# A change to a kernel

A Trainium2 kernel in Tile for eight cores. Each change is traced through the code before it is run; then its result is given, and at the end why.

## The reference

~~~python
import numpy as np
import jax
import jax.numpy as jnp
def _softmax(x, axis=-1):
    return jax.nn.softmax(x, axis=axis)
def _gelu(x):
    return jax.nn.gelu(x, approximate=True)
def _silu(x):
    return jax.nn.silu(x)
def _sigmoid(x):
    return jax.nn.sigmoid(x)
def _layernorm(x, axis=-1, eps=1e-05):
    m = jnp.mean(x, axis=axis, keepdims=True)
    v = jnp.var(x, axis=axis, keepdims=True)
    return (x - m) / jnp.sqrt(v + eps)
def _scatter_add(tgt, idx, src, axis=0):
    return tgt.at[idx].add(src)
def _segment_sum(src, seg, n):
    return jax.ops.segment_sum(src, seg, n)
kernel_name = 'mk_prb_d1_jaxref_r8_9a3f7e'
def setup_float32(seed: int=0):
    np.random.seed(seed)
    _w = jnp.asarray
    def _L0_attn_setup():
        import jax, jax.numpy as jnp
        import numpy as np
        B, S, E, H = (4, 256, 128, 16)
        D = E // H
        def _split_heads(x):
            b, s, _ = x.shape
            return x.reshape(b, s, H, D).transpose(0, 2, 1, 3)
        key = jax.random.key(0)
        ks = jax.random.split(key, 6)
        scale = 1.0 / np.sqrt(E)
        return {'inputs': jax.random.normal(ks[0], (B, S, E), dtype=jnp.float32), 'Wq': jax.random.normal(ks[1], (E, E), dtype=jnp.float32) * scale, 'bq': jnp.zeros((E,), dtype=jnp.float32), 'Wk': jax.random.normal(ks[2], (E, E), dtype=jnp.float32) * scale, 'bk': jnp.zeros((E,), dtype=jnp.float32), 'Wv': jax.random.normal(ks[3], (E, E), dtype=jnp.float32) * scale, 'bv': jnp.zeros((E,), dtype=jnp.float32), 'Wo': jax.random.normal(ks[4], (E, E), dtype=jnp.float32) * scale, 'bo': jnp.zeros((E,), dtype=jnp.float32)}
    _L0_attn_in = _L0_attn_setup()
    def _L0_ffn_setup():
        import jax, jax.numpy as jnp
        import numpy as np
        TOP_K = 2
        key = jax.random.key(0)
        k0, k1, k2, k3, k4 = jax.random.split(key, 5)
        B, S, D, H, E = (4, 256, 128, 256, 8)
        x = jax.random.normal(k0, (B, S, D), dtype=jnp.float32)
        router_w = jax.random.normal(k1, (E, D), dtype=jnp.float32) * D ** (-0.5)
        w_gate = jax.random.normal(k2, (E, D, H), dtype=jnp.float32) * D ** (-0.5)
        w_up = jax.random.normal(k3, (E, D, H), dtype=jnp.float32) * D ** (-0.5)
        w_down = jax.random.normal(k4, (E, H, D), dtype=jnp.float32) * H ** (-0.5)
        return {'x': x, 'router_w': router_w, 'w_gate': w_gate, 'w_up': w_up, 'w_down': w_down}
    _L0_ffn_in = _L0_ffn_setup()
    _d = {'L0_attn_inputs': _L0_attn_in['inputs'], 'L0_attn_Wq': _L0_attn_in['Wq'], 'L0_attn_bq': _L0_attn_in['bq'], 'L0_attn_Wk': _L0_attn_in['Wk'], 'L0_attn_bk': _L0_attn_in['bk'], 'L0_attn_Wv': _L0_attn_in['Wv'], 'L0_attn_bv': _L0_attn_in['bv'], 'L0_attn_Wo': _L0_attn_in['Wo'], 'L0_attn_bo': _L0_attn_in['bo'], 'L0_ffn_router_w': _L0_ffn_in['router_w'], 'L0_ffn_w_gate': _L0_ffn_in['w_gate'], 'L0_ffn_w_up': _L0_ffn_in['w_up'], 'L0_ffn_w_down': _L0_ffn_in['w_down']}
    _x0 = _d['L0_attn_inputs']
    _d['L0_attn_inputs'] = jax.random.normal(jax.random.fold_in(jax.random.key(0), 1), (4, 1024, 128), dtype=_x0.dtype)
    del _x0
    return _d
def reference_float32(L0_attn_inputs, L0_attn_Wq, L0_attn_bq, L0_attn_Wk, L0_attn_bk, L0_attn_Wv, L0_attn_bv, L0_attn_Wo, L0_attn_bo, L0_ffn_router_w, L0_ffn_w_gate, L0_ffn_w_up, L0_ffn_w_down):
    def _L0_attn_ref(inputs, Wq, bq, Wk, bk, Wv, bv, Wo, bo):
        import jax, jax.numpy as jnp
        import numpy as np
        B, S, E, H = (4, 256, 128, 16)
        D = E // H
        def _split_heads(x):
            b, s, _ = x.shape
            return x.reshape(b, s, H, D).transpose(0, 2, 1, 3)
        q = _split_heads(inputs @ Wq + bq)
        k = _split_heads(inputs @ Wk + bk)
        v = _split_heads(inputs @ Wv + bv)
        inv_sqrt_d = jnp.float32(1.0) / jnp.sqrt(jnp.float32(D))
        scores = jnp.einsum('bhqd,bhkd->bhqk', q, k) * inv_sqrt_d
        weights = jax.nn.softmax(scores, axis=-1)
        attn = jnp.einsum('bhqk,bhkd->bhqd', weights, v)
        attn = attn.transpose(0, 2, 1, 3).reshape(inputs.shape[0], -1, E)
        return attn @ Wo + bo
    def _L0_ffn_ref(x, router_w, w_gate, w_up, w_down):
        import jax, jax.numpy as jnp
        import numpy as np
        TOP_K = 2
        B, S, D = x.shape
        E = router_w.shape[0]
        xt = x.reshape(-1, D)
        logits = xt @ router_w.T
        topk_vals, topk_idx = jax.lax.top_k(logits, TOP_K)
        g = jax.nn.sigmoid(topk_vals)
        g = g / (g.sum(axis=-1, keepdims=True) + 1e-10)
        out = jnp.zeros_like(xt)
        for e in range(E):
            ge = jnp.sum(jnp.where(topk_idx == e, g, jnp.zeros_like(g)), axis=-1)
            h = jax.nn.silu(xt @ w_gate[e]) * (xt @ w_up[e])
            out = out + ge[:, None] * (h @ w_down[e])
        return out.reshape(B, S, D)
    x = L0_attn_inputs
    xn = _layernorm(x, axis=-1)
    x = x + _L0_attn_ref(xn, L0_attn_Wq, L0_attn_bq, L0_attn_Wk, L0_attn_bk, L0_attn_Wv, L0_attn_bv, L0_attn_Wo, L0_attn_bo) + _L0_ffn_ref(xn, L0_ffn_router_w, L0_ffn_w_gate, L0_ffn_w_up, L0_ffn_w_down)
    return x
_drawn_inputs = setup_float32
def setup_float32(seed=0):
    import zlib
    import numpy as np
    out = dict(_drawn_inputs(seed))
    spreads = {'L0_attn_bq': (0.0, 0.8),
     'L0_attn_bk': (0.0, 0.8),
     'L0_attn_bv': (0.0, 0.1),
     'L0_attn_bo': (0.0, 0.1)}
    factors = {}
    for name, (base, spread) in spreads.items():
        noise = np.random.default_rng([zlib.crc32(name.encode()), seed]).standard_normal(out[name].shape)
        drawn = base * np.exp(spread * noise) if base else spread * noise
        out[name] = jnp.asarray(drawn.astype(out[name].dtype))
    for name, factor in factors.items():
        out[name] = (out[name] * factor).astype(out[name].dtype)
    return out
def setup_inputs():
    return {k: jnp.asarray(v).astype(jnp.bfloat16) for k, v in setup_float32(0).items()}
def reference(**inputs):
    out = reference_float32(**{k: v.astype(jnp.float32) for k, v in inputs.items()})
    return jax.tree.map(lambda v: v.astype(jnp.bfloat16), out)
~~~

## The kernel

This version passes the check below. Lines that stand in the diff are not repeated here, as marked.

~~~python
import concourse.bass as bass
from concourse import mybir
from concourse.libnrt import (
    PhysicalAddress,
    get_dma_mask_from_physical,
    logical_to_physical_core_id,
)
F32 = mybir.dt.float32
BF16 = mybir.dt.bfloat16
I32 = mybir.dt.int32
ALU = mybir.AluOpType
ACT = mybir.ActivationFunctionType
AX = mybir.AxisListType
SAFE_SCORE = 70.0
def input_shard_spec():
    return {"L0_attn_inputs": (("core_a", "core_b"), None, None)}
def kernel(tc, ins, outs):
    nc = tc.nc
    out = outs[0]
    x_in = ins["L0_attn_inputs"]
    Wq, Wk, Wv, Wo = (ins["L0_attn_" + n] for n in ("Wq", "Wk", "Wv", "Wo"))
    bq, bk, bv, bo = (ins["L0_attn_" + n] for n in ("bq", "bk", "bv", "bo"))
    rw, wg, wu, wd = (ins["L0_ffn_" + n] for n in ("router_w", "w_gate", "w_up", "w_down"))
    PE, DVE, POOL, SP, ACTE = (
        mybir.EngineType.PE,
        mybir.EngineType.DVE,
        mybir.EngineType.Pool,
        mybir.EngineType.SP,
        mybir.EngineType.Activation,
    )
# ... lines 31 to 40 stand in the diff
        x_sb = cp.tile([128, 2, 4, 128], BF16, name="x_sb")
        xv = x_in[0].rearrange("(h p j) d -> h p j d", h=2, p=128, j=4)
        nc.sync.dma_start(out=x_sb[:, 0], in_=xv[0])
        nc.sync.dma_start(out=x_sb[:, 1], in_=xv[1])
# ... lines 45 to 53 stand in the diff
        nc.sync.dma_start(out=wvo[:, 0], in_=Wv[:, :])
# ... lines 55 to 77 stand in the diff
        ident = cp.tile([128, 128], BF16, name="ident")
        nc.gpsimd.memset(ident[:], 1.0)
        nc.gpsimd.affine_select(
# ... lines 81 to 95 stand in the diff
            out=blk[:], in_=blk[:], compare_op=ALU.is_ge, fill=0.0,
            base=0, pattern=[[-8, 16]], channel_multiplier=1,
        )
        nc.gpsimd.affine_select(
# ... lines 100 to 107 stand in the diff
        for i in range(8):
            nc.vector.bn_stats(out=stats[:, i], in_=x_sb[:, i // 4, i % 4])
        for i in range(8):
# ... lines 111 to 213 stand in the diff
                nc.tensor.matmul(
                    w[:, j * 128 : (j + 1) * 128], lhsT=xnT[:, h, j * 128 : (j + 1) * 128], rhs=wvo[:, 0],
                    start=True, stop=True,
                )
            nc.vector.tensor_tensor(
                out=vext[:, 4 * h : 4 * h + 4, :, 0:8],
                in0=w[:].rearrange("p (b h d) -> p b h d", h=16, d=8),
                in1=bvo_bc[:, 0].rearrange("p (h d) -> p h d", d=8).unsqueeze(1).to_broadcast([128, 4, 16, 8]),
                op=ALU.add,
            )
        xm = cp.tile([128, 4, 128], BF16, name="xm")
        mr = cp.tile([128, 2, 4], F32, name="mr")
        xmT = cp.tile([128, 4, 128], BF16, name="xmT")
        rwT = cp.tile([128, 8], BF16, name="rwT")
# ... lines 228 to 238 stand in the diff
            mvv = mv[:].rearrange("p (h j) s -> p h j s", h=2)
# ... lines 240 to 248 stand in the diff
            for j in range(4):
                nc.tensor.transpose(tr[:, j], xm[:, j], ident[:])
            nc.tensor.transpose(tr[:, 4, 0:8], rw_sb[:], ident[0:8, 0:8])
            nc.vector.tensor_copy(out=xmT[:], in_=tr[:, 0:4])
            nc.vector.tensor_copy(out=rwT[:], in_=tr[:, 4, 0:8])
        def logits():
            w = pw.tile([128, 5, 8], F32, name="w", tag="w")
            for j in range(4):
                nc.tensor.matmul(w[:, j], lhsT=xmT[:, j], rhs=rwT[:], start=True, stop=True)
            nc.tensor.matmul(w[:, 4], lhsT=ones[:, 0:128], rhs=rwT[:], start=True, stop=True)
            nc.vector.tensor_copy(out=lgc[:], in_=w[:])
            nc.gpsimd.tensor_tensor(
                out=mw[:], in0=mr[:, 0].unsqueeze(2).to_broadcast([128, 4, 8]),
                in1=lgc[:, 4].unsqueeze(1).to_broadcast([128, 4, 8]), op=ALU.mult,
            )
            nc.gpsimd.tensor_tensor(out=lg[:], in0=lgc[:, 0:4], in1=mw[:], op=ALU.subtract)
            nc.gpsimd.tensor_tensor(
                out=lg[:], in0=lg[:], in1=mr[:, 1].unsqueeze(2).to_broadcast([128, 4, 8]), op=ALU.mult
            )
        def top2():
            for j in range(4):
                nc.vector.max(out=mx8[:, j], in_=lg[:, j])
            nc.vector.memset(mx8[:, :, 2:8], 3.0e38)
            for j in range(4):
                nc.vector.match_replace(out=rep[:, j], in_to_replace=mx8[:, j], in_values=lg[:, j], imm_value=-3.0e38)
            nc.vector.tensor_tensor(out=sel[:], in0=rep[:], in1=lg[:], op=ALU.not_equal)
            nc.scalar.activation(th[:], lg[:], ACT.Tanh, scale=0.5)
            nc.gpsimd.tensor_scalar(out=th[:], in0=th[:], scalar1=1.0, scalar2=0.5, op0=ALU.add, op1=ALU.mult)
            nc.gpsimd.tensor_tensor(out=th[:], in0=th[:], in1=sel[:], op=ALU.mult)
        def gates():
            nc.vector.reduce_sum(out=gs[:], in_=th[:], axis=AX.X)
            nc.vector.tensor_scalar_add(gs[:], gs[:], 1e-10)
            nc.vector.reciprocal(gs[:], gs[:])
            nc.vector.tensor_scalar(out=gs[:], in0=gs[:], scalar1=0.5, scalar2=None, op0=ALU.mult)
# ... lines 283 to 403 stand in the diff
                    o_ps[hf] = po.tile([128, 2, 16, 9], F32, name="o_ps", tag="o")
                for b in range(2):
# ... lines 406 to 412 stand in the diff
                        )
                        fresh = False
        def norm(hf):
            o = o_ps[hf]
            rl = hpool.tile([128, 2, 16, 1], F32, name="rl")
            nc.vector.reciprocal(rl[:], o[:, :, :, 8:9])
            nc.vector.tensor_tensor(
# ... lines 420 to 438 stand in the diff
        ov = out[:].rearrange("b (h p j) d -> p (b h) (j d)", h=2, p=128, j=4)
        def gather(cc, hf):
            mine = outb[:, 2 * hf : 2 * hf + 2].rearrange("p j d -> p (j d)")
            nc.sync.dma_start(out=ov[:, 0, hf * 256 : (hf + 1) * 256], in_=mine)
            for arm in tc.SwitchCoreId([POOL], n=128):
                base = arm.logical - arm.logical % 8
                phys = [logical_to_physical_core_id(base + k, arm.node_id_4) % 128 for k in range(8)]
                masks = [get_dma_mask_from_physical(phys[k], phys[0]) for k in range(8)]
                r = arm.logical % 8
                if r == 0:
                    if hf == 0:
                        cc.wait_entry_barrier(synchronizes=[recv[:]])
                    cc.wait_inc(cc.sems[hf], sum(m.bit_count() for m in masks[1:]), acquire=[recv[:, hf]])
                else:
                    to = PhysicalAddress.from_phys(phys[0], node_id=arm.node_id_4)
                    cc.remote_dma(
                        recv[:, hf, r], mine,
# ... lines 456 to 489 stand in the diff
~~~

## The check

Each version is built for the chip and then run in the instruction-level simulator with its race detector on. The run must end, and the outputs must be finite and agree with the reference within bounds. A version can fail by a data race, a semaphore race, a deadlock, NaN or inf, wrong values, a read of memory that it has not written, or a refusal by the build. The simulator fills memory that was never written with NaN and refuses most reads of bytes that still belong to an earlier tile. Tile gives a tile its slot at its first write; tiles of one tag take their slots in the order in which the code first writes them, while other ready work may be reordered; a deadlock over slots is found when the kernel is built. The race detector takes semaphore waits and drains, with what follows from them, as order. Queue order serves between TensorE's matmuls and transposes, except in the row-tile case below; on another engine it does not order a compute instruction's write after an earlier compute instruction's read, whatever the distance. It also counts as data races, when nothing orders them, two engines on one PSUM bank and 32-partition quadrant, reads included; two matmuls from different row tiles of one tiling mode into one bank and quadrant; and two Pool instructions in which different Q7 cores both read or both write the same 16 partitions, the cores being counted from each operand's start partition. A wait on an engine's compute instruction covers its earlier compute instructions. Most reads of SBUF or PSUM bytes last written under another tensor's name are refused, padding included.

## Change 1, to the kernel above

~~~diff
--- before.py
+++ after.py
@@ -31,10 +31,10 @@
     INV = 1.0 / (8.0**0.5)
     with (
         tc.sbuf_pool(name="const", bufs=1) as cp,
-        tc.sbuf_pool(name="pp", bufs=5) as ppool,
+        tc.sbuf_pool(name="pp", bufs=6) as ppool,
         tc.sbuf_pool(name="hp", bufs=3) as hpool,
-        tc.psum_pool(name="ps", bufs=2) as ps,
-        tc.psum_pool(name="pw", bufs=2) as pw,
+        tc.psum_pool(name="ps", bufs=3) as ps,
+        tc.psum_pool(name="pw", bufs=1) as pw,
         tc.psum_pool(name="po", bufs=1) as po,
         tc.manual_schedule(engines={PE, DVE, ACTE, SP}),
     ):
@@ -45,9 +45,9 @@
         wqk = cp.tile([128, 2, 128], BF16, name="wqk")
         nc.sync.dma_start(out=wqk[:, 0], in_=Wq[:, :])
         nc.sync.dma_start(out=wqk[:, 1], in_=Wk[:, :])
-        brow = cp.tile([1, 2, 128], BF16, name="brow")
-        nc.gpsimd.dma_start(out=brow[:, 0], in_=bq[:].unsqueeze(0))
-        nc.gpsimd.dma_start(out=brow[:, 1], in_=bk[:].unsqueeze(0))
+        bqk = cp.tile([128, 2], BF16, name="bqk")
+        nc.scalar.dma_start(out=bqk[:, 0:1], in_=bq[:].unsqueeze(1))
+        nc.scalar.dma_start(out=bqk[:, 1:2], in_=bk[:].unsqueeze(1))
         wg_sb = cp.tile([128, 8, 256], BF16, name="wg_sb")
         nc.sync.dma_start(out=wg_sb[:, 0:2], in_=wg[0:2].rearrange("e d h -> d e h"))
         wvo = cp.tile([128, 2, 128], BF16, name="wvo")
@@ -55,23 +55,10 @@
         bvo_bc = cp.tile([128, 2, 128], BF16, name="bvo_bc")
         nc.sync.dma_start(out=bvo_bc[:, 0], in_=bv[:].unsqueeze(0).to_broadcast([128, 128]))
         rw_sb = cp.tile([8, 128], BF16, name="rw_sb")
-        nc.gpsimd.dma_start(out=rw_sb[:], in_=rw[:, :])
+        nc.sync.dma_start(out=rw_sb[:], in_=rw[:, :])
         nc.sync.dma_start(out=wg_sb[:, 2:8], in_=wg[2:8].rearrange("e d h -> d e h"))
-        wu_sb = cp.tile([128, 8, 256], BF16, name="wu_sb")
-        nc.sync.dma_start(out=wu_sb[:], in_=wu[:].rearrange("e d h -> d e h"))
-        wd_sb = cp.tile([128, 8, 2, 128], BF16, name="wd_sb")
-        nc.sync.dma_start(out=wd_sb[:], in_=wd[:].rearrange("e (c p) d -> p e c d", p=128))
-        nc.sync.dma_start(out=wvo[:, 1], in_=Wo[:, :])
-        nc.sync.dma_start(out=bvo_bc[:, 1], in_=bo[:].unsqueeze(0).to_broadcast([128, 128]))
         ones = cp.tile([128, 512], BF16, name="ones")
         nc.vector.memset(ones[:], 1.0)
-        wqkp = cp.tile([128, 2, 16, 32], BF16, name="wqkp")
-        nc.vector.memset(wqkp[:], 0.0)
-        vext = cp.tile([128, 8, 16, 9], BF16, name="vext")
-        nc.vector.memset(vext[:], 1.0)
-        nmT = cp.tile([128, 3, 512], BF16, name="nmT")
-        nc.vector.memset(nmT[:], 0.0)
-        mx8 = cp.tile([128, 4, 8], F32, name="mx8")
         half = nc.partition_id(engines=[DVE]) % 2
         eps = cp.tile([128, 1], F32, name="eps")
         nc.gpsimd.memset(eps[:], 1e-5)
@@ -81,15 +68,6 @@
             out=ident[:], in_=ident[:], compare_op=ALU.is_equal, fill=0.0,
             base=0, pattern=[[-1, 128]], channel_multiplier=1,
         )
-        browp = cp.tile([1, 2, 16, 32], BF16, name="browp")
-        nc.gpsimd.memset(browp[:], 0.0)
-        nc.gpsimd.memset(browp[:, 1, :, 8:9], 1.0)
-        nc.gpsimd.tensor_copy(
-            out=browp[:, :, :, 0:8], in_=brow[:].rearrange("p t (h d) -> p t h d", d=8)
-        )
-        nc.gpsimd.tensor_copy(
-            out=wqkp[:, :, :, 0:8], in_=wqk[:].rearrange("p t (h d) -> p t h d", d=8)
-        )
         blk = cp.tile([128, 16], F32, name="blk")
         nc.gpsimd.memset(blk[:], INV)
         nc.gpsimd.affine_select(
@@ -100,8 +78,15 @@
             out=blk[:], in_=blk[:], compare_op=ALU.is_ge, fill=0.0,
             base=7, pattern=[[8, 16]], channel_multiplier=-1,
         )
+        qT = cp.tile([128, 4, 512], BF16, name="qT")
+        kT = cp.tile([128, 4, 2, 512], BF16, name="kT")
+        nc.gpsimd.memset(qT[:], 0.0)
+        nc.gpsimd.memset(kT[:], 1.0)
+        vext = cp.tile([128, 8, 16, 9], BF16, name="vext")
+        scr = cp.tile([128, 2], F32, name="scr")
+        nc.scalar.activation(scr[:, 0:1], eps[:], ACT.Sqrt)
         warm = ps.tile([128, 2, 512], F32, name="warm", tag="s")
-        for i in range(14):
+        for i in range(11):
             nc.tensor.matmul(warm[:, i % 2], lhsT=ones[:, 0:128], rhs=ones[:], start=True, stop=True)
         stats = cp.tile([128, 8, 6], F32, name="stats")
         mv = cp.tile([128, 8, 2], F32, name="mv")
@@ -111,103 +96,97 @@
             nc.vector.bn_aggr(out=mv[:, i], in_=stats[:, i])
         std = cp.tile([128, 8], F32, name="std")
         nc.scalar.activation(std[:], mv[:, :, 1], ACT.Sqrt, bias=eps[:, 0:1])
+        nc.scalar.activation(scr[:, 1:2], eps[:], ACT.Tanh)
         rstd = cp.tile([128, 8], F32, name="rstd")
         nc.vector.reciprocal(rstd[:], std[:])
         nmr = cp.tile([128, 8], F32, name="nmr")
         nc.vector.scalar_tensor_tensor(
             out=nmr[:], in0=mv[:, :, 0], scalar=-1.0, in1=rstd[:], op0=ALU.mult, op1=ALU.mult
         )
+        bcol = cp.tile([128, 2], F32, name="bcol")
+        nc.gpsimd.tensor_copy(out=bcol[:], in_=bqk[:])
         xn = cp.tile([128, 2, 4, 128], BF16, name="xn")
         for i in range(8):
-            o, a = xn[:, i // 4, i % 4], x_sb[:, i // 4, i % 4]
-            if i in (2, 6):
-                nc.scalar.activation(o, a, ACT.Identity, scale=rstd[:, i : i + 1], bias=nmr[:, i : i + 1])
-            else:
-                eng = nc.gpsimd if i in (3, 7) else nc.vector
-                eng.tensor_scalar(
-                    out=o, in0=a, scalar1=rstd[:, i : i + 1], scalar2=nmr[:, i : i + 1],
-                    op0=ALU.mult, op1=ALU.add,
-                )
-        bcol_ps = pw.tile([128, 16], F32, name="bcol_ps", tag="w")
-        bp = browp[:].rearrange("p t (s g) c -> p t s (g c)", g=4)
-        for t in range(2):
-            for s in range(4):
-                c = 4 * t + s
-                nc.tensor.matmul(bcol_ps[:, c : c + 1], lhsT=bp[:, t, s], rhs=ones[0:1, 0:1], start=True, stop=True)
-            nc.tensor.matmul(bcol_ps[:, 8 + t : 9 + t], lhsT=brow[:, t], rhs=ones[0:1, 0:1], start=True, stop=True)
-        bcol = cp.tile([128, 10], F32, name="bcol")
-        tp = pw.tile([128, 8, 128], BF16, name="tp", tag="w")
-        for i in range(8):
-            nc.tensor.transpose(tp[:, i], xn[:, i // 4, i % 4], ident[:])
-        tpv = tp[:].rearrange("p (h j) t -> p h (j t)", h=2)
+            eng = nc.gpsimd if i in (2, 5, 7) else nc.vector
+            eng.tensor_scalar(
+                out=xn[:, i // 4, i % 4], in0=x_sb[:, i // 4, i % 4], scalar1=rstd[:, i : i + 1],
+                scalar2=nmr[:, i : i + 1], op0=ALU.mult, op1=ALU.add,
+            )
+        nc.gpsimd.memset(vext[:], 1.0)
+        ab = cp.tile([128, 2], F32, name="ab")
+        nc.vector.scalar_tensor_tensor(
+            out=ab[:], in0=bcol[:], scalar=-1.0, in1=bcol[:], op0=ALU.mult, op1=ALU.max
+        )
+        tp = ps.tile([128, 2, 8, 128], BF16, name="tp", tag="s")
+        for i in (0, 1, 3, 4, 2, 6, 5, 7):
+            nc.tensor.transpose(tp[:, i // 4, i % 4], xn[:, i // 4, i % 4], ident[:])
+        tpv = tp[:, :, 0:4].rearrange("p h j t -> p h (j t)")
         xnT = cp.tile([128, 2, 512], BF16, name="xnT")
         xnTm = cp.tile([128, 512], BF16, name="xnTm")
         nc.vector.tensor_copy(out=xnTm[:], in_=tpv[:, bass.ds(half, 1)].squeeze(1))
-        nc.scalar.activation(xnT[:, 1], tpv[:, 1], ACT.Copy)
-        nc.vector.tensor_copy(out=xnT[:, 0], in_=tpv[:, 0])
-        nc.vector.tensor_copy(out=bcol[:], in_=bcol_ps[:, 0:10])
-        wp = wqkp[:].rearrange("p t (s g) c -> p t s (g c)", g=4)
-        qT = cp.tile([128, 4, 512], BF16, name="qT")
-        kT = cp.tile([128, 4, 2, 512], BF16, name="kT")
+        nc.scalar.activation(xnT[:, 0], tpv[:, 0], ACT.Copy)
+        nc.vector.tensor_copy(out=xnT[:, 1], in_=tpv[:, 1])
         cq = pw.tile([128, 512], F32, name="cq", tag="w")
+        ck = ps.tile([128, 2, 512], F32, name="ck", tag="s")
         nc.tensor.matmul(cq[:], lhsT=wqk[:, 0], rhs=xnTm[:], start=True, stop=True)
-        q0 = pw.tile([128, 512], F32, name="q0", tag="w")
-        nc.tensor.matmul(q0[:], lhsT=wp[:, 0, 0], rhs=xnTm[:], start=True, stop=True)
-        ck = ps.tile([128, 2, 512], F32, name="ck", tag="s")
-        k0 = ps.tile([128, 2, 512], F32, name="k0", tag="s")
-        for h in range(2):
+        for h in (1, 0):
             nc.tensor.matmul(ck[:, h], lhsT=wqk[:, 1], rhs=xnT[:, h], start=True, stop=True)
-        for h in range(2):
-            nc.tensor.matmul(k0[:, h], lhsT=wp[:, 1, 0], rhs=xnT[:, h], start=True, stop=True)
-        nc.scalar.activation(qT[:, 0], q0[:], ACT.Identity, bias=bcol[:, 0:1])
-        nc.scalar.activation(kT[:, 0], k0[:], ACT.Identity, bias=bcol[:, 4:5])
+        qc = cp.tile([128, 512], BF16, name="qc")
+        kc = cp.tile([128, 2, 512], BF16, name="kc")
+        nc.scalar.activation(qc[:], cq[:], ACT.Identity, bias=bcol[:, 0:1])
+        nc.scalar.activation(kc[:], ck[:], ACT.Identity, bias=bcol[:, 1:2])
         am = cp.tile([128, 2], F32, name="am")
         nc.vector.tensor_reduce(out=am[:, 0:1], in_=cq[:], axis=AX.X, op=ALU.max, apply_absolute_value=True)
         nc.vector.tensor_reduce(
             out=am[:, 1:2], in_=ck[:].rearrange("p a b -> p (a b)"), axis=AX.X, op=ALU.max,
             apply_absolute_value=True,
         )
-        ab = cp.tile([128, 2], F32, name="ab")
-        nc.vector.scalar_tensor_tensor(
-            out=ab[:], in0=bcol[:, 8:10], scalar=-1.0, in1=bcol[:, 8:10], op0=ALU.mult, op1=ALU.max
-        )
+        qv = qT[:].rearrange("(g c) s q -> g c s q", g=4)
+        kv = kT[:].rearrange("(g c) s h q -> g c s (h q)", g=4)
+        for s in range(4):
+            rows = slice(32 * s, 32 * s + 32)
+            for g in range(4):
+                r0 = 32 * s + 8 * g
+                nc.sync.dma_start(out=qT[32 * g : 32 * g + 8, s], in_=qc[r0 : r0 + 8])
+                nc.sync.dma_start(out=kT[32 * g : 32 * g + 8, s], in_=kc[r0 : r0 + 8])
+        wu_sb = cp.tile([128, 8, 256], BF16, name="wu_sb")
+        nc.sync.dma_start(out=wu_sb[:], in_=wu[:].rearrange("e d h -> d e h"))
+        wd_sb = cp.tile([128, 8, 2, 128], BF16, name="wd_sb")
+        nc.sync.dma_start(out=bvo_bc[:, 1], in_=bo[:].unsqueeze(0).to_broadcast([128, 128]))
+        nc.sync.dma_start(out=wd_sb[:], in_=wd[:].rearrange("e (c p) d -> p e c d", p=128))
+        nc.sync.dma_start(out=wvo[:, 1], in_=Wo[:, :])
         nc.vector.tensor_tensor(out=am[:], in0=am[:], in1=ab[:], op=ALU.add)
         pr = cp.tile([128, 1], F32, name="pr")
         nc.vector.tensor_tensor(out=pr[:], in0=am[:, 0:1], in1=am[:, 1:2], op=ALU.mult)
         hg = cp.tile([128, 16, 512], BF16, name="hg")
-        NF = 4
-        def wg_mm(dst, c):
-            nc.tensor.matmul(
-                dst, lhsT=wg_sb[:, c // 2, (c % 2) * 128 : (c % 2 + 1) * 128], rhs=xnTm[:], start=True, stop=True
-            )
-        fill = []
-        for c0 in range(0, NF, 2):
+        def gate_mm(c0):
             gp = ps.tile([128, 2, 512], F32, name="gp", tag="s")
-            for i in range(2):
-                wg_mm(gp[:, i], c0 + i)
+            for c in (c0, c0 + 1):
+                nc.tensor.matmul(
+                    gp[:, c - c0], lhsT=wg_sb[:, c // 2, (c % 2) * 128 : (c % 2 + 1) * 128], rhs=xnTm[:],
+                    start=True, stop=True,
+                )
+            return gp
+        def gate_tanh(gp):
             tt = hpool.tile([128, 2, 512], F32, name="tt")
             nc.scalar.activation(tt[:], gp[:], ACT.Tanh, scale=0.5)
-            fill.append((c0, gp, tt))
+            return tt
+        def gate_mul(c0, gp, tt):
+            nc.vector.scalar_tensor_tensor(
+                out=hg[:, c0 : c0 + 2], in0=tt[:], scalar=1.0, in1=gp[:], op0=ALU.add, op1=ALU.mult
+            )
+        fill0 = []
+        for c0 in (0, 2):
+            gp = gate_mm(c0)
+            fill0.append((c0, gp, gate_tanh(gp)))
         bd_ps = pw.tile([1, 16], F32, name="bd_ps", tag="w")
         nc.tensor.matmul(bd_ps[:], lhsT=pr[:], rhs=blk[:], start=True, stop=True)
         bmax = cp.tile([1, 1], F32, name="bmax")
         nc.vector.reduce_max(out=bmax[:], in_=bd_ps[:], axis=AX.X)
         okf = cp.tile([1, 1], I32, name="okf")
         nc.vector.tensor_scalar(out=okf[:], in0=bmax[:], scalar1=SAFE_SCORE, scalar2=None, op0=ALU.is_le)
-        for c0, gp, tt in fill:
-            nc.vector.scalar_tensor_tensor(
-                out=hg[:, c0 : c0 + 2], in0=tt[:], scalar=1.0, in1=gp[:], op0=ALU.add, op1=ALU.mult
-            )
-        def proj(s, t, h):
-            w = pw.tile([128, 512], F32, name="w", tag="w")
-            nc.tensor.matmul(w[:], lhsT=wp[:, t, s], rhs=xnT[:, h] if t else xnTm[:], start=True, stop=True)
-            bias = bcol[:, 4 * t + s : 4 * t + s + 1]
-            if t:
-                nc.vector.tensor_scalar(out=kT[:, s, h], in0=w[:], scalar1=bias, scalar2=None, op0=ALU.add)
-            else:
-                nc.vector.scalar_tensor_tensor(
-                    out=qT[:, s], in0=w[:], scalar=bias, in1=nmT[:, s - 1], op0=ALU.add, op1=ALU.add
-                )
+        for f in fill0:
+            gate_mul(*f)
         def vproj(h):
             w = pw.tile([128, 512], F32, name="w", tag="w")
             for j in range(4):
@@ -228,11 +207,16 @@
         lgc = cp.tile([128, 5, 8], F32, name="lgc")
         lg = cp.tile([128, 4, 8], F32, name="lg")
         mw = cp.tile([128, 4, 8], F32, name="mw")
+        mx8 = cp.tile([128, 4, 8], F32, name="mx8")
         rep = cp.tile([128, 4, 8], F32, name="rep")
         sel = cp.tile([128, 4, 8], F32, name="sel")
         th = cp.tile([128, 4, 8], F32, name="th")
         gs = cp.tile([128, 4], F32, name="gs")
         gate = cp.tile([128, 4, 8], BF16, name="gate")
+        gT = cp.tile([8, 512], BF16, name="gT")
+        gD = nc.dram_tensor("gD", [8, 512], BF16)
+        gB = cp.tile([128, 8, 512], BF16, name="gB")
+        xge = cp.tile([128, 8, 512], BF16, name="xge")
         xbo = cp.tile([128, 4, 128], F32, name="xbo")
         def own():
             nc.vector.tensor_copy(out=xm[:], in_=x_sb[:, bass.ds(half, 1)].squeeze(1))
@@ -240,9 +224,6 @@
             nc.vector.tensor_copy(out=mr[:, 0], in_=mvv[:, bass.ds(half, 1), :, 0].squeeze(1))
             nc.vector.tensor_copy(
                 out=mr[:, 1], in_=rstd[:].rearrange("p (h j) -> p h j", h=2)[:, bass.ds(half, 1)].squeeze(1)
-            )
-            nc.gpsimd.tensor_tensor(
-                out=xbo[:], in0=xm[:], in1=bvo_bc[:, 1].unsqueeze(1).to_broadcast([128, 4, 128]), op=ALU.add
             )
         def xtr():
             tr = pw.tile([128, 5, 128], BF16, name="tr", tag="w")
@@ -283,121 +264,94 @@
             nc.vector.tensor_tensor(
                 out=gate[:], in0=th[:], in1=gs[:].unsqueeze(2).to_broadcast([128, 4, 8]), op=ALU.mult
             )
-        xge = cp.tile([128, 8, 512], BF16, name="xge")
+        def gate_bc():
+            w = pw.tile([8, 512], F32, name="w", tag="w")
+            for j in range(4):
+                nc.tensor.matmul(
+                    w[:, j * 128 : (j + 1) * 128], lhsT=gate[:, j], rhs=ident[:], start=True, stop=True
+                )
+            nc.vector.tensor_copy(out=gT[:], in_=w[:])
+            nc.sync.dma_start(out=gD[:], in_=gT[:])
+            for e in range(0, 8, 4):
+                nc.sync.dma_start(
+                    out=gB[:, e : e + 4], in_=gD[e : e + 4].unsqueeze(0).to_broadcast([128, 4, 512])
+                )
+            nc.gpsimd.tensor_tensor(
+                out=xbo[:], in0=xm[:], in1=bvo_bc[:, 1].unsqueeze(1).to_broadcast([128, 4, 128]), op=ALU.add
+            )
         def scale_x(e):
-            w = pw.tile([128, 512], F32, name="w", tag="w")
-            for j in range(4):
-                nc.tensor.matmul(
-                    w[:, j * 128 : (j + 1) * 128], lhsT=gate[:, j, e : e + 1].to_broadcast([128, 128]),
-                    rhs=ident[:], start=True, stop=True,
-                )
-            nc.vector.tensor_tensor(out=xge[:, e], in0=w[:], in1=xnTm[:], op=ALU.mult)
-        def gact(c):
-            w = pw.tile([128, 512], F32, name="w", tag="w")
-            wg_mm(w[:], c)
-            t1 = hpool.tile([128, 512], F32, name="t1")
-            nc.scalar.activation(t1[:], w[:], ACT.Tanh, scale=0.5)
-            nc.vector.scalar_tensor_tensor(
-                out=hg[:, c], in0=t1[:], scalar=1.0, in1=w[:], op0=ALU.add, op1=ALU.mult
-            )
-        acc = po.tile([128, 4, 128], F32, name="acc", tag="acc")
-        hts = {}
+            nc.vector.tensor_tensor(out=xge[:, e], in0=gB[:, e], in1=xnTm[:], op=ALU.mult)
+        hT = cp.tile([128, 16, 512], BF16, name="hT")
         def up(c):
             w = pw.tile([128, 512], F32, name="w", tag="w")
             nc.tensor.matmul(
                 w[:], lhsT=wu_sb[:, c // 2, (c % 2) * 128 : (c % 2 + 1) * 128], rhs=xge[:, c // 2],
                 start=True, stop=True,
             )
-            hts[c] = hpool.tile([128, 512], BF16, name="hT")
-            nc.vector.tensor_tensor(out=hts[c][:], in0=hg[:, c], in1=w[:], op=ALU.mult)
-        def down(c):
-            for j in range(4):
+            nc.vector.tensor_tensor(out=hT[:, c], in0=hg[:, c], in1=w[:], op=ALU.mult)
+        res = cp.tile([128, 4, 128], F32, name="res")
+        accs = {}
+        def down(hf, c):
+            if c == 0:
+                accs[hf] = pw.tile([128, 2, 128], F32, name="acc", tag="w")
+            for j in range(2):
+                q0 = (2 * hf + j) * 128
                 nc.tensor.matmul(
-                    acc[:, j], lhsT=hts[c][:, j * 128 : (j + 1) * 128], rhs=wd_sb[:, c // 2, c % 2],
-                    start=(c == 0 and j == 0), stop=False, skip_group_check=True,
-                )
-        side = []
-        for s in (1, 2, 3):
-            side += [(proj, s, 0, 0), (proj, s, 1, 0), (proj, s, 1, 1)]
-            if s == 1:
-                side += [(own,), (xtr,), (logits,)]
-            if s == 2:
-                side += [(gact, 4), (top2,), (gact, 5), (gates,)]
-        prev = None
-        for e in range(8):
-            side.append((scale_x, e))
-            for c in (2 * e, 2 * e + 1):
-                if c >= 6:
-                    side.append((gact, c))
-            for c in (2 * e, 2 * e + 1):
-                side.append((up, c))
-                if prev is not None:
-                    side.append((down, prev))
-                prev = c
-        side.append((down, prev))
+                    accs[hf][:, j], lhsT=hT[:, c, q0 : q0 + 128], rhs=wd_sb[:, c // 2, c % 2],
+                    start=(c == 0 and j == 0), stop=(c == 15 and j == 1), skip_group_check=True,
+                )
+            if c == 15:
+                nc.vector.tensor_tensor(
+                    out=res[:, 2 * hf : 2 * hf + 2], in0=accs[hf][:], in1=xbo[:, 2 * hf : 2 * hf + 2], op=ALU.add
+                )
         ok = nc.values_load(okf[0:1, 0:1], engines=[PE, DVE], min_val=0, max_val=1)
         with tc.If(ok == 0, preferred_fallthrough_block=False):
-            for s in range(4):
-                if s == 0:
-                    qs, ks = qT[:, 0], kT[:, 0]
-                else:
-                    qf = hpool.tile([128, 512], BF16, name="qf")
-                    kf = hpool.tile([128, 2, 512], BF16, name="kf")
-                    qs, ks = qf[:], kf[:]
-                    for t, h in ((0, 0), (1, 0), (1, 1)):
-                        w = pw.tile([128, 512], F32, name="w", tag="w")
-                        nc.tensor.matmul(
-                            w[:], lhsT=wp[:, t, s], rhs=xnT[:, h] if t else xnTm[:], start=True, stop=True
-                        )
-                        nc.vector.tensor_scalar(
-                            out=ks[:, h] if t else qs, in0=w[:],
-                            scalar1=bcol[:, 4 * t + s : 4 * t + s + 1], scalar2=None, op0=ALU.add,
-                        )
+            for j in range(4):
                 nm = hpool.tile([128, 4, 4, 32], BF16, name="nm")
                 nc.vector.memset(nm[:], 0.0)
-                for j in range(4):
-                    for g in range(4):
-                        m2 = hpool.tile([128, 2], F32, name="m2")
-                        for kk in range(2):
-                            sc = pw.tile([128, 512], F32, name="sc", tag="w")
-                            nc.tensor.matmul(
-                                sc[:],
-                                lhsT=qs[32 * g : 32 * g + 32, j * 128 : (j + 1) * 128],
-                                rhs=ks[32 * g : 32 * g + 32, kk],
-                                start=True, stop=True,
-                            )
-                            nc.vector.tensor_reduce(out=m2[:, kk : kk + 1], in_=sc[:], axis=AX.X, op=ALU.max)
-                        nc.vector.tensor_reduce(
-                            out=nm[:, j, g, 8:9], in_=m2[:], axis=AX.X, op=ALU.max, negate=True,
+                for h in range(16):
+                    s, g = divmod(h, 4)
+                    m2 = hpool.tile([128, 2], F32, name="m2")
+                    for kk in range(2):
+                        sc = pw.tile([128, 512], F32, name="sc", tag="w")
+                        nc.tensor.matmul(
+                            sc[:],
+                            lhsT=qT[32 * g : 32 * g + 32, s, j * 128 : (j + 1) * 128],
+                            rhs=kT[32 * g : 32 * g + 32, s, kk],
+                            start=True, stop=True,
                         )
+                        nc.vector.tensor_reduce(out=m2[:, kk : kk + 1], in_=sc[:], axis=AX.X, op=ALU.max)
+                    nc.vector.tensor_reduce(
+                        out=nm[:, s, g, 8:9], in_=m2[:], axis=AX.X, op=ALU.max, negate=True,
+                    )
                 nt = pw.tile([128, 4, 128], BF16, name="nt", tag="w")
-                for j in range(4):
-                    nc.tensor.transpose(nt[:, j], nm[:, j].rearrange("p g c -> p (g c)"), ident[:])
-                ntv = nt[:].rearrange("p j q -> p (j q)")
-                if s == 0:
-                    nc.vector.tensor_tensor(out=qT[:, 0], in0=qT[:, 0], in1=ntv, op=ALU.add)
-                else:
-                    nc.vector.tensor_copy(out=nmT[:, s - 1], in_=ntv)
-        units = [(hf, s, kbp, g) for hf in range(2) for s in range(4) for kbp in range(4) for g in range(4)]
-        groups = [units[i : i + 2] for i in range(0, len(units), 2)]
-        NG = len(groups)
+                for s in range(4):
+                    nc.tensor.transpose(nt[:, s], nm[:, s].rearrange("p g c -> p (g c)"), ident[:])
+                nc.vector.tensor_tensor(
+                    out=qT[:, :, j * 128 : (j + 1) * 128], in0=qT[:, :, j * 128 : (j + 1) * 128],
+                    in1=nt[:], op=ALU.add,
+                )
+        quads = [(hf, s, kbp) for hf in range(2) for s in range(4) for kbp in range(4)]
+        NQ = len(quads)
         o_ps = [None, None]
         outb = cp.tile([128, 4, 128], BF16, name="outb")
         at = cp.tile([128, 4, 16, 8], BF16, name="at")
-        def scores(grp):
-            st = ps.tile([128, 2, 512], F32, name="st", tag="s")
+        def scores(k):
+            hf, s, kbp = quads[k]
+            st = [ps.tile([128, 2, 512], F32, name="st", tag="s") for _ in range(2)]
             for b in range(2):
-                for i, (hf, s, kbp, g) in enumerate(grp):
-                    kb = 2 * kbp + b
+                kb = 2 * kbp + b
+                for g in range(4):
                     nc.tensor.matmul(
-                        st[:, i, b * 256 : (b + 1) * 256],
+                        st[g // 2][:, g % 2, b * 256 : (b + 1) * 256],
                         lhsT=kT[32 * g : 32 * g + 32, s, kb // 4, (kb % 4) * 128 : (kb % 4 + 1) * 128],
                         rhs=qT[32 * g : 32 * g + 32, s, hf * 256 : (hf + 1) * 256],
                         start=True, stop=True,
                     )
             return st
-        def pvmul(grp, pt):
-            for i, (hf, s, kbp, g) in enumerate(grp):
+        def pvmul(k, pts):
+            hf, s, kbp = quads[k]
+            for g in range(4):
                 h = 4 * s + g
                 fresh = o_ps[hf] is None
                 if fresh:
@@ -406,7 +360,7 @@
                     for j in range(2):
                         nc.tensor.matmul(
                             o_ps[hf][:, j, h],
-                            lhsT=pt[:, i, b * 256 + j * 128 : b * 256 + (j + 1) * 128],
+                            lhsT=pts[g // 2][:, g % 2, b * 256 + j * 128 : b * 256 + (j + 1) * 128],
                             rhs=vext[:, 2 * kbp + b, h],
                             start=fresh, stop=(kbp == 3 and h == 15 and b == 1 and j == 1),
                             skip_group_check=True,
@@ -420,19 +374,18 @@
                 out=at[:, 2 * hf : 2 * hf + 2], in0=o[:, :, :, 0:8], in1=rl[:].to_broadcast([128, 2, 16, 8]),
                 op=ALU.mult,
             )
-        def finish(hf):
+        atT = cp.tile([128, 4, 128], BF16, name="atT")
+        def attr(hf):
             atp = pw.tile([128, 2, 128], BF16, name="atp", tag="w")
             for j in range(2):
                 nc.tensor.transpose(atp[:, j], at[:, 2 * hf + j].rearrange("p h d -> p (h d)"), ident[:])
-            atT = hpool.tile([128, 2, 128], BF16, name="atT")
-            nc.vector.tensor_copy(out=atT[:], in_=atp[:])
+            nc.vector.tensor_copy(out=atT[:, 2 * hf : 2 * hf + 2], in_=atp[:])
+        def finish(hf):
+            w = pw.tile([128, 2, 128], F32, name="w", tag="w")
             for j in range(2):
-                nc.tensor.matmul(
-                    acc[:, 2 * hf + j], lhsT=atT[:, j], rhs=wvo[:, 1], start=False, stop=True, skip_group_check=True
-                )
+                nc.tensor.matmul(w[:, j], lhsT=atT[:, 2 * hf + j], rhs=wvo[:, 1], start=True, stop=True)
             nc.vector.tensor_tensor(
-                out=outb[:, 2 * hf : 2 * hf + 2], in0=acc[:, 2 * hf : 2 * hf + 2],
-                in1=xbo[:, 2 * hf : 2 * hf + 2], op=ALU.add,
+                out=outb[:, 2 * hf : 2 * hf + 2], in0=w[:], in1=res[:, 2 * hf : 2 * hf + 2], op=ALU.add,
             )
         recv = cp.tile([128, 2, 8, 256], BF16, name="recv")
         nc.gpsimd.memset(recv[:], 0.0)
@@ -456,34 +409,61 @@
                         remote_sem=cc.sems[hf], pid=to.pnc, routing_id=to.rid, dma_engine_mask=masks[r],
                     )
             nc.sync.dma_start(out=ov[:, 1:8, hf * 256 : (hf + 1) * 256], in_=recv[:, hf, 1:8])
+        NG = 6
+        early = {0: [(vproj, 0)], 1: [(xtr,)], 2: [(top2,)], 3: [(gate_bc,)]}
+        late = {0: [(vproj, 1), (own,)], 1: [(logits,)], 2: [(gates,)]}
+        side = []
+        for e in range(8):
+            side += [(scale_x, e), (up, 2 * e), (up, 2 * e + 1)]
+        for hf in range(2):
+            side += [(down, hf, c) for c in range(16)]
+            if hf == 0:
+                side += ["half", (attr, 0), (finish, 0), "send"]
+        sent = False
+        cost = {up: 427, down: 220, attr: 250, finish: 250}
         with tc.collective(replica_groups=[list(range(8))], shared_outs=[recv[:]], sems=2) as cc:
-            sts = [scores(groups[0]), scores(groups[1])]
-            vproj(0)
-            vproj(1)
-            credit = 0.0
-            pend = None
-            sent = False
-            for gi, grp in enumerate(groups):
-                pt = ppool.tile([128, 2, 512], BF16, name="pt")
-                nc.scalar.activation(pt[:], sts[gi][:], ACT.Exp, scale=INV)
-                if gi + 2 < NG:
-                    sts.append(scores(groups[gi + 2]))
-                if pend is not None:
-                    pvmul(*pend)
-                pend = (grp, pt)
-                if gi == NG // 2:
-                    norm(0)
-                credit += 1.25
-                while credit >= 1 and side:
-                    f, *args = side.pop(0)
-                    f(*args)
-                    if f is not down and f is not own:
-                        credit -= 1
-                if not side and not sent and gi > NG // 2:
-                    finish(0)
-                    gather(cc, 0)
-                    sent = True
-            pvmul(*pend)
+            def run(items, budget):
+                while items and budget > 0:
+                    it = items.pop(0)
+                    if it == "half":
+                        if k <= NQ // 2:
+                            side.insert(0, it)
+                            return
+                        continue
+                    if it == "send":
+                        gather(cc, 0)
+                        continue
+                    it[0](*it[1:])
+                    budget -= cost.get(it[0], 0)
+            nxt = scores(0)
+            prev = None
+            for k in range(NQ):
+                sts, pts = nxt, []
+                for st in sts:
+                    pt = ppool.tile([128, 2, 512], BF16, name="pt")
+                    nc.scalar.activation(pt[:], st[:], ACT.Exp, scale=INV)
+                    pts.append(pt)
+                if prev is not None:
+                    pvmul(*prev)
+                    if k == NQ // 2:
+                        norm(0)
+                prev = (k, pts)
+                if k < NG:
+                    gp = gate_mm(4 + 2 * k)
+                    gate_mul(4 + 2 * k, gp, gate_tanh(gp))
+                for f, *a in early.get(k, []):
+                    f(*a)
+                if k >= 5:
+                    run(side, 300)
+                if k + 1 < NQ:
+                    nxt = scores(k + 1)
+                for f, *a in late.get(k, []):
+                    f(*a)
+                if k >= 5:
+                    run(side, 300)
+            run(side, 1e9)
+            pvmul(*prev)
             norm(1)
+            attr(1)
             finish(1)
             gather(cc, 1)
~~~

### Trace

1. The hunks in order.
 - Pools: `pp` goes 5 to 6, `ps` 2 to 3, `pw` 2 to 1; tag `acc` leaves `po`.
 - Loads: `brow` becomes `bqk` [128,2] on the ACT queue; `rw_sb` moves to SP; `wu`, `wd`, `Wo`, `bo` load later.
 - `wqkp`, `browp`, `nmT` go; `qT` (0.0), `kT` (1.0) and `vext` are filled by Pool; `scr` is new; warm matmuls go 14 to 11.
 - `tp` moves to tag `s` with two banks; `qc`/`kc` are projected once and 32 DMAs spread them by head into `qT`/`kT`.
 - `gate_mm`/`gate_tanh`/`gate_mul`; `gate_bc` through DRAM `gD` into `gB`; `hT`, `res`, and `acc` in `pw`.
 - The fallback loops over query blocks; scores run in quads; `attr` and `finish` are split; a new main loop with `run`.

2. PSUM space. A `ps` tile is [128,2,512] F32 = 4096 bytes, two banks; three slots make 6. `pw` holds at most 2048 bytes, 1 bank. `o_ps` is 2*16*9*4 = 1152 bytes, 1 bank. The sum is 8 of 8. `tp` is 2*8*128*2 = 4096 bytes, so each h has its own bank. It fits. The large new SBUF tiles are `hT` 16 KiB, `gB` 8 KiB and `pp` +2 KiB; with `hg` 16, `kT` 8, `xge` 8, `recv` 8 and the rest, the total is near 150 KiB, far below the limit.

3. Slots of tag `s`. First writes run warm, tp, ck, gp0, gp2, st0a, st0b, gp4, st1a, st1b, gp6. Is the third tile back always released by an earlier instruction? st0a needs ck: `kc` and the reduce precede it. st0b needs gp0: `gate_mul(*f)` precedes the `If`. gp4 needs gp2: same. st1a needs st0a, whose exp is issued at the head of k=0, and st1b needs st0b likewise. gp6 needs gp4, multiplied at k=0. For k>=6 only st tiles remain, two per trip, and each exp is emitted before `scores(k + 1)`. No cycle.

4. The single `pw` slot. `accs[hf]` lives from c=0 to c=15. Does another `w` tile open between? `side` is all 8 experts' `scale_x`/`up`, then 16 downs, then `"half"`, `attr`, `finish`, `"send"`, then 16 downs. Early and late items end at k=3 and `run` starts at k=5. At 300 per call, one `up` runs per call: 16 ups fill k=5 to 12; two downs per call fill k=13 to 16. At k=17 `"half"` passes, then `attr(0)` and `finish(0)`. `res` reads `accs[0]` at c=15, before `attr` opens the slot. `attr(1)` follows `run(side, 1e9)`. Nothing overlaps a live accumulator.

5. `po` slot and `pp`. `pvmul(15)` is issued at k=16, then `norm(0)`; `pvmul(16)` at k=17 opens `o_ps[1]`. `attr(0)` cannot precede `norm(0)` because of `if k <= NQ // 2`. Live `pt` tiles number 4 at most, of 6. The only `start` in an `o_ps` bank is the first matmul's, and in `acc` `c == 0 and j == 0`; the Trainium skill's PSUM page says later groups then overwrite on clear bits. Closed.

6. Head layout. Row 32s+8g+c of `qc` is feature c of head 4s+g; it goes to `qT[32 * g : 32 * g + 8, s]`. Shapes are [8,512] to [8,512], and [8,2,512] for k. First: s=0,g=0 rows 0-7; middle: s=2,g=1 rows 72-79 to partitions 32-39; last: rows 120-127 to 96-103. The other 24 rows are q=0 against k=1, adding 0. Both tensors are wholly written by Pool memsets, tracked tiles, before the DMAs. No NaN.

7. Fallback. `nm[:, s, g, 8:9]` transposes to partition 32g+8, where `kT` is 1, so -max is added to every score of that query. `nm` is zeroed entirely. `sc` on one slot alternates with a DVE reduce, so row tiles in that bank are separated by a wait.

8. Row tiles in `scores`. `st[g // 2][:, g % 2, ...]`: g=0,1 take two banks of the first tile, g=2,3 two of the second; both b of one g share its bank and row tile. The next trip waits for the exp. No conflict.

9. Two engines on one bank. ACT reads `cq` for `qc` while DVE reduces `cq`; likewise `ck`. DVE reads `tpv[:, bass.ds(half, 1)]`, whose bank now depends on the core, beside ACT on `tpv[:, 0]`. Tile serializes same-bank pairs within a tensor. With a runtime offset the access must count as both banks; the same kind of slice already orders `x_sb` and `mv` reads, although `tp` formerly had just one bank. Small residue of doubt.

10. Bias and statistics. `bcol` is a Pool cast of `bqk`, DMA-filled in both columns; it is indexed by feature, as are `cq` and `ck`. `ab`, `pr` and `blk` keep feature order. `scr` is written only. `eps` is written by Pool ahead of its ACT reads. Pool operands all begin at partition 0, so each core keeps its own partitions. `qv`, `kv`, `rows` are unused views.

11. Gates. Output [8,128] = `gate[:, j]`.T times identity: columns j*128. `own` (late 0), `xtr` (early 1), `logits` (late 1), `top2` (early 2), `gates` (late 2), `gate_bc` (early 3) are in dependency order. `mx8` is filled by `max` before its partial memset. `gT` to `gD`, then `gD[e : e + 4]` broadcast to 128 partitions, e=0 and 4: all 8 experts. `scale_x(0)` comes at k=5.

12. Is the `gD` load ordered after the store? Both sit on SP, and the Trainium skill's DMA page states that queue order does not order a read after an earlier DMA's write; a completion wait is needed. `gD` comes from `nc.dram_tensor`, not a pool. Tile inserts waits from access history; if it covers this DRAM tensor the load waits, if not this is a race. The printed lines contain no explicit wait, nor any sign that dependency tracking is off for it. This stays the largest open risk.

13. Values. `hg` = 2*silu, halved in `gs`; `gB` holds the same bf16 gate as before, multiplied by `xnTm`. `hg` 14,15 are written at k=5 and read by `up` at k=12. `res` = ffn + x + bo, and `finish` adds the projection. `xbo` is written at k=3, after `own`; `bo` is loaded earlier in SP order. `vext` ones come before `vproj`, and both halves are written at k=0, before `pvmul` at k=1.

14. Collective. `gather` keeps its body; calls remain hf 0, then 1. `"send"` follows `finish(0)`, and `outb` halves are disjoint. `SwitchCoreId` and the semaphores are unchanged.

15. Weighing. Slots, banks, heads, bits and values close. The riskiest new access is the `gD` round trip; it rests on Tile's tracked store-to-load dependency, next the runtime-indexed `tp` read. Neither is shown to fail, so a pass is forecast, with a data race as the leading alternative.

Verdict before the run: it passes the check (chance of passing: 69 in 100).

### Result

The version passed the check.

## Why change 1 passed

A near version produced NaN or inf:

~~~text
concourse.bass_interp.WorkerFailure: Worker process crashed during simulation: 1 (exit code 1), 2 (exit code 1), 3 (exit code 1), 4 (exit code 1), 5 (exit code 1), 6 (exit code 1), 7 (exit code 1), 8 (exit code 1)
Worker 1 raised bass_rust.NonfiniteError: atp_1431 has 32768 nan elements, 100%
(The other workers' errors are in this exception's `raised`, and on stderr.)
~~~

From that version to this one:

~~~diff
--- before.py
+++ after.py
@@ -416,9 +416,8 @@
         for e in range(8):
             side += [(scale_x, e), (up, 2 * e), (up, 2 * e + 1)]
-        side.append((attr, 0))
         for hf in range(2):
             side += [(down, hf, c) for c in range(16)]
             if hf == 0:
-                side += [(finish, 0), "send"]
+                side += ["half", (attr, 0), (finish, 0), "send"]
         sent = False
         cost = {up: 427, down: 220, attr: 250, finish: 250}
@@ -427,4 +426,9 @@
                 while items and budget > 0:
                     it = items.pop(0)
+                    if it == "half":
+                        if k <= NQ // 2:
+                            side.insert(0, it)
+                            return
+                        continue
                     if it == "send":
                         gather(cc, 0)
~~~

`attr(0)` transposes `at[:, 0:2]`, which only `norm(0)` writes, at `k == NQ // 2`, that is k=16 of `NQ` = 2·4·4 = 32. A budget paces the `side` list, so emission order in the Python code decides whether the write comes first. Tile orders accesses in the order in which they are traced; it does not move a read behind a later write.

With `up: 427` against a budget of 300, one `up` goes per call: 16 ups fill k=5 to 12. Downs at 220 go two per call: 16 fill k=13 to 16. `attr(0)` therefore comes at k=17, after `norm(0)`. The marker's `if k <= NQ // 2` would hold it in any case; with these costs it is first popped at k=17 and never returns early, so the move behind the downs already suffices.

In the near version `side.append((attr, 0))` follows the 16 ups directly, so `attr(0)` is emitted at k=13, three trips before `norm(0)`, and the PE transposes an unwritten `at`. The message fits: `atp` is [128, 2, 128] = 32768 elements, and 32768 are NaN, 100%. The rule, that never-written memory holds NaN, is the checker's; the order comes from the code.

The trace in hindsight. Step 5 decided it: "`attr(0)` cannot precede `norm(0)`", together with step 4's count of trips, both of which recount correctly. Step 2's "near 150 KiB" is false: the printed tiles add to about 135 KiB per partition; the fit stands. Step 15 ranked the `gD` round trip as riskiest, while the near version broke at the `at` order that step 5 had closed. Steps 9 and 12 left builder behaviour open, the runtime-indexed `tp` read and the tracking of `gD`; the pass settles both for the simulator and its race detector, and a chip was not run.

To carry over. When a change lets a cost budget decide when queued pieces of work are emitted, count the trips to each consumer and compare them with the trip that emits its producer, and check for a guard that holds if the costs change.
